# Up-projection residuals split between two engines, a continuous gather and scatter pipeline, a moved down-weight load and a reordered last chunk

A Trainium2 kernel in raw Bass, reviewed for correctness before it was run.

## The reference

~~~python
import numpy as np
import jax
import jax.numpy as jnp
def _softmax(x, axis=-1):
    return jax.nn.softmax(x, axis=axis)
def _gelu(x):
    return jax.nn.gelu(x, approximate=True)
def _silu(x):
    return jax.nn.silu(x)
def _sigmoid(x):
    return jax.nn.sigmoid(x)
def _layernorm(x, axis=-1, eps=1e-05):
    m = jnp.mean(x, axis=axis, keepdims=True)
    v = jnp.var(x, axis=axis, keepdims=True)
    return (x - m) / jnp.sqrt(v + eps)
def _scatter_add(tgt, idx, src, axis=0):
    return tgt.at[idx].add(src)
def _segment_sum(src, seg, n):
    return jax.ops.segment_sum(src, seg, n)
kernel_name = 'mk_adaln_ffn_d1_seqx_r4_86e2f0'
def setup_inputs(seed: int=0):
    np.random.seed(seed)
    _w = jnp.asarray
    def _rec_inputs():
        import jax
        import jax.numpy as jnp
        _rk = jax.random.key(seed)
        x = -7.109e-05 + 0.9999 * jax.random.normal(jax.random.fold_in(_rk, 1), (8, 256, 1024), jnp.float32)
        _lenS = 256 - jax.random.randint(jax.random.fold_in(_rk, 7), (8,), 0, max(1, 256 // 4) + 1, jnp.int32)
        _lenS2 = 256 - jax.random.randint(jax.random.fold_in(_rk, 8), (8,), 0, max(1, 256 // 4) + 1, jnp.int32)
        itok_B_0_15 = jax.random.randint(jax.random.fold_in(_rk, 11), (8,), 0, 16, jnp.int32)
        return (x, itok_B_0_15)
    x, itok_B_0_15 = _rec_inputs()
    def _L0_cond_setup():
        import jax, jax.numpy as jnp
        import numpy as np
        MAX_LORAS = 16
        IN, OUT = (1024, 1024)
        B, S = (8, 512)
        key = jax.random.key(seed)
        k1, k2, k3 = jax.random.split(key, 3)
        x = jax.random.normal(k1, (B, S, IN), dtype=jnp.float32)
        adapter_ids = jax.random.randint(k2, (B,), 0, MAX_LORAS)
        weight = jax.random.normal(k3, (MAX_LORAS, OUT, IN), dtype=jnp.float32) * 0.02
        return {'x': x, 'adapter_ids': adapter_ids, 'weight': weight}
    _L0_cond_all = _L0_cond_setup()
    _L0_cond_in = {k: v for k, v in _L0_cond_all.items() if k in ('weight',)}
    del _L0_cond_all
    def _L0_ffn_setup():
        import jax, jax.numpy as jnp
        import numpy as np
        B, L, H, Dh, M = (4, 512, 16, 64, 256)
        D = H * Dh
        key = jax.random.key(seed)
        kx, ku, kd, kp = jax.random.split(key, 4)
        x = jax.random.normal(kx, (B, L, D), dtype=jnp.float32)
        up = jax.random.normal(ku, (H, Dh, M), dtype=jnp.float32)
        down = jax.random.normal(kd, (H, M, Dh), dtype=jnp.float32)
        perm = jax.random.permutation(kp, D)
        return {'x': x, 'up': up, 'down': down, 'perm': perm}
    _L0_ffn_all = _L0_ffn_setup()
    _L0_ffn_in = {k: v for k, v in _L0_ffn_all.items() if k in ('up', 'down', 'perm')}
    del _L0_ffn_all
    return {'x': x, 'itok_B_0_15': itok_B_0_15, 'L0_cond_weight': _L0_cond_in['weight'], 'L0_ffn_up': _L0_ffn_in['up'], 'L0_ffn_down': _L0_ffn_in['down'], 'L0_ffn_perm': _L0_ffn_in['perm']}
def reference(x, itok_B_0_15, L0_cond_weight, L0_ffn_up, L0_ffn_down, L0_ffn_perm):
    import jax
    import jax.numpy as jnp
    def _L0_cond_ref(x, adapter_ids, weight):
        import jax, jax.numpy as jnp
        import numpy as np
        MAX_LORAS = 16
        IN, OUT = (1024, 1024)
        B, S = (8, 512)
        w = weight[adapter_ids]
        return jnp.einsum('bsi,boi->bso', x, w)
    def _L0_ffn_ref(x, up, down, perm):
        import jax, jax.numpy as jnp
        import numpy as np
        B, L, H, Dh, M = (4, 512, 16, 64, 256)
        D = H * Dh
        b, l, Dm = x.shape
        h, d = (up.shape[0], up.shape[1])
        unperm = jnp.argsort(perm)
        t = x.reshape(b * l, Dm)
        t = t[:, perm]
        t = t.reshape(b * l, h, d)
        t = jnp.einsum('bhd,hdm->bhm', t, up)
        t = jax.nn.gelu(t, approximate=False)
        t = jnp.einsum('bhm,hmd->bhd', t, down)
        t = t.reshape(b * l, h * d)
        t = t[:, unperm]
        out = t.reshape(b, l, Dm)
        return out
    x = x + _L0_ffn_ref(_L0_cond_ref(x, itok_B_0_15, L0_cond_weight), L0_ffn_up, L0_ffn_down, L0_ffn_perm)
    return x
_drawn_inputs = setup_inputs
def setup_inputs(seed=0):
    import zlib
    import numpy as np
    out = dict(_drawn_inputs(seed))
    spreads = {}
    factors = {}
    for name, (base, spread) in spreads.items():
        noise = np.random.default_rng([zlib.crc32(name.encode()), seed]).standard_normal(out[name].shape)
        drawn = base * np.exp(spread * noise) if base else spread * noise
        out[name] = jnp.asarray(drawn.astype(out[name].dtype))
    for name, factor in factors.items():
        out[name] = (out[name] * factor).astype(out[name].dtype)
    return out
~~~

## The kernel before

This version passed the check below.

~~~python
from contextlib import ExitStack
import numpy as np
import concourse.bass as bass
from concourse import mybir
F32 = mybir.dt.float32
F32R = mybir.dt.float32r
I32 = mybir.dt.int32
ALU = mybir.AluOpType
ACT = mybir.ActivationFunctionType
P = 128
B, S, D = 8, 256, 1024
NW = 16
H, DH, M = 16, 64, 256
KT = D // P
OU = 256
OT = OU // P
LPB = D // OU
BC = 2
CH = B // BC
TOK = BC * S
LU = BC * LPB
FU = H // 2
MT = M // P
HALF = KT // 2
PIECES = 4
PK = KT // PIECES
WRAW, WS, XS = 4, 2, 2
TG, SS, HS, XR, YS = 4, 2, 2, 8, 2
LAG = 3
PROLOGUE = [("L", i) for i in range(LU)]
LEAD = 2
BODY = [("L", i) for i in range(LEAD)]
for _i in range(LEAD, LU):
    BODY += [("L", _i), ("F", _i - LEAD)]
BODY += [("F", i) for i in range(LU - LEAD, FU)]
UP_STEPS = (3, 4, 5, 7)
EPILOGUE = [("F", i) for i in range(FU)]
def build(nc, x_cols, x_rows, w, up, down, perm, ids, out_rows):
    y_rows = nc.dram_tensor("y_rows", [CH * D, TOK], F32, kind="Internal").ap()
    ctx = ExitStack()
    with ctx:
        def sb(name, shape, dt):
            return ctx.enter_context(nc.sbuf_tensor(name, shape, dt))
        def pb(name, shape):
            return ctx.enter_context(nc.psum_tensor(name, shape, F32))
        def sem(name):
            return ctx.enter_context(nc.semaphore(name))
        idx = sb("idx", [P, CH, FU], I32)
        w_raw = sb("w_raw", [P, WRAW, KT, OU], F32)
        w_hi = sb("w_hi", [P, WS, KT, OU], F32R)
        w_lo = sb("w_lo", [P, WS, KT, OU], F32R)
        x_raw = sb("x_raw", [P, KT, S], F32)
        x_hi = sb("x_hi", [P, XS, KT, S], F32R)
        x_lo = sb("x_lo", [P, XS, KT, S], F32R)
        up_hi = sb("up_hi", [P, H, M], F32R)
        up_lo = sb("up_lo", [P, H, M], F32R)
        down_sb = sb("down_sb", [P, H, MT, DH], F32)
        y_out = sb("y_out", [P, YS, OT, S], F32)
        t_raw = sb("t_raw", [P, TG, TOK], F32)
        t_split = sb("t_split", [P, SS, 2, TOK], F32R)
        hidden = sb("hidden", [P, HS, 2, MT, TOK], F32)
        rows = sb("rows", [P, XR, TOK], F32)
        up_raw = hidden[:, 0, :, :, :].rearrange("p h m t -> p (h m t)").rearrange("p (h m) -> p h m", h=H // 2)
        ps_y = [pb(f"ps_y{i}", [P, OT, S]) for i in range(2)]
        ps_up = [pb(f"ps_up{i}", [P, MT, TOK]) for i in range(2)]
        ps_dn = [pb(f"ps_dn{i}", [P, TOK]) for i in range(2)]
        perm_in = sem("perm_in")
        w_in = [sem(f"w_in{i}") for i in range(WRAW)]
        x_in = sem("x_in")
        first_w_in = [sem(f"first_w_in{n}") for n in range(PIECES)]
        first_x_in = [sem(f"first_x_in{n}") for n in range(PIECES)]
        up_in = sem("up_in")
        down_in = sem("down_in")
        y_parked = [sem(f"y_parked{i}") for i in range(YS)]
        t_in = [sem(f"t_in{i}") for i in range(TG)]
        rows_in = [sem(f"rows_in{i}") for i in range(XR)]
        out_written = [sem(f"out_written{i}") for i in range(XR)]
        first_w_hi = sem("first_w_hi")
        first_w_lo = sem("first_w_lo")
        first_x_hi = sem("first_x_hi")
        first_x_lo = sem("first_x_lo")
        idx_ready = sem("idx_ready")
        w_hi_done = sem("w_hi_done")
        w_lo_done = sem("w_lo_done")
        x_hi_done = sem("x_hi_done")
        x_lo_done = sem("x_lo_done")
        up_hi_done = sem("up_hi_done")
        up_lo_done = sem("up_lo_done")
        lora_done = sem("lora_done")
        y_copied = sem("y_copied")
        t_hi_done = sem("t_hi_done")
        t_lo_done = sem("t_lo_done")
        up_done = sem("up_done")
        gelu_done = sem("gelu_done")
        down_done = sem("down_done")
        added = sem("added")
        block = ctx.enter_context(nc.Block())
        def over_chunks(eng, steps):
            steps(0, None, True)
            with eng.Fori(1, CH - 1) as c:
                steps(c, c - 1, True)
            steps(CH - 1, CH - 2, False)
            steps(None, CH - 1, False)
        def up_part(n):
            half = n // 2
            below, above = slice(0, DH), slice(DH, P)
            own = (below, above)[half]
            return slice(half * H // 2, (half + 1) * H // 2), own, own if n % 2 == 0 else (above, below)[half]
        def plan(lora, ffn):
            return BODY if lora is not None and ffn is not None else PROLOGUE if ffn is None else EPILOGUE
        @block.sync
        def _(sp):
            def adapter_of(b):
                return sp.value_load(ids[0:1, bass.ds(b, 1)], min_val=0, max_val=NW - 1)
            def load_x(b):
                if isinstance(b, int) and b == 1:
                    sp.wait_ge(first_x_lo, PIECES)
                else:
                    sp.wait_ge(x_lo_done, b - 1)
                sp.dma_start(x_raw[:, :, :], x_cols[bass.ds(b, 1), :, :, :].rearrange("a p k s -> (a p) k s")).then_inc(x_in, 16)
            def load_w(chunk, i, adapter):
                g = LU * chunk + i
                if isinstance(g, int) and g == WRAW:
                    sp.wait_ge(first_w_lo, PIECES)
                elif not isinstance(g, int) or g > WRAW:
                    sp.wait_ge(w_lo_done, 2 * (g - WRAW))
                sp.dma_start(w_raw[:, i % WRAW, :, :],
                             w[bass.ds(adapter * LPB + i % LPB, 1), :, :, :].rearrange("a p k o -> (a p) k o")
                             ).then_inc(w_in[i % WRAW], 16)
            adapter = adapter_of(0)
            for n in range(PIECES):
                k = slice(n * PK, (n + 1) * PK)
                sp.dma_start(w_raw[:, 0, k, :],
                             w[bass.ds(adapter * LPB, 1), :, k, :].rearrange("a p k o -> (a p) k o")).then_inc(first_w_in[n], 16)
            for i in range(1, LPB):
                load_w(0, i, adapter)
            load_x(1)
            adapter = adapter_of(1)
            for i in range(LPB, LU):
                if i == LU - 2:
                    sp.dma_start(up_raw[:, :, :], up).then_inc(up_in, 16)
                load_w(0, i, adapter)
            with sp.Fori(1, CH) as chunk:
                for r in range(BC):
                    load_x(BC * chunk + r)
                    adapter = adapter_of(BC * chunk + r)
                    for i in range(LPB * r, LPB * (r + 1)):
                        load_w(chunk, i, adapter)
        @block.gpsimd
        def _(pool):
            pool.dma_start(idx[:, 0, :], perm).then_inc(perm_in, 16)
            for n in range(PIECES):
                k = slice(n * PK, (n + 1) * PK)
                pool.wait_ge(first_x_hi, n + 1)
                nc.gpsimd.tensor_tensor(x_lo[:, 0, k, :], x_raw[:, k, :], x_hi[:, 0, k, :].bitcast(F32),
                                        ALU.subtract).then_inc(first_x_lo, 1)
            pool.dma_start(down_sb[:, :, :, :], down).then_inc(down_in, 16)
            pool.wait_ge(perm_in, 16)
            for chunk in range(1, CH):
                nc.gpsimd.tensor_scalar(idx[:, chunk, :], idx[:, 0, :], D * chunk, None, ALU.add).then_inc(idx_ready, 1)
            pool.wait_ge(idx_ready, CH - 1)
            for chunk in range(CH):
                def rows_of(i):
                    return bass.IndirectOffsetOnAxis(ap=idx[:, chunk, i:i + 1], axis=0)
                def scatter(i):
                    pool.wait_ge(added, FU * chunk + i + 1)
                    nc.gpsimd.indirect_dma_start(out_rows, rows_of(i), rows[:, i, :], None).then_inc(out_written[i], 16)
                for s in range(YS):
                    pool.wait_ge(y_parked[s], 16 * (LU // YS) * (chunk + 1))
                for i in range(FU):
                    f = FU * chunk + i
                    if f >= TG:
                        pool.wait_ge(t_lo_done, f - TG + 1)
                    nc.gpsimd.indirect_dma_start(t_raw[:, i % TG, :], None, y_rows[0:D * (chunk + 1), :], rows_of(i)).then_inc(t_in[i % TG], 16)
                    if chunk > 0:
                        pool.wait_ge(out_written[i], 16 * chunk)
                    nc.gpsimd.indirect_dma_start(rows[:, i, :], None, x_rows, rows_of(i)).then_inc(rows_in[i], 16)
                    if i >= LAG:
                        scatter(i - LAG)
                for i in range(FU - LAG, FU):
                    scatter(i)
            for s in range(XR):
                pool.wait_ge(out_written[s], 16 * CH)
        @block.scalar
        def _(act):
            def w_high(chunk, i):
                g = LU * chunk + i
                act.wait_ge(w_in[i % WRAW], 16 * ((LU // WRAW) * chunk + i // WRAW + (i % WRAW > 0)))
                if not isinstance(g, int) or g >= WS:
                    act.wait_ge(lora_done, g - WS + 1)
                for n in range(2):
                    k = slice(n * HALF, (n + 1) * HALF)
                    nc.scalar.activation(w_hi[:, i % WS, k, :], w_raw[:, i % WRAW, k, :], ACT.Copy).then_inc(w_hi_done, 1)
            def x_high(b, slot):
                act.wait_ge(x_in, 16 * b)
                if not isinstance(b, int) or b >= XS:
                    act.wait_ge(lora_done, LPB * (b - XS + 1))
                nc.scalar.activation(x_hi[:, slot, :, :], x_raw[:, :, :], ACT.Copy).then_inc(x_hi_done, 1)
            def y_away(chunk, i):
                g = LU * chunk + i
                row, tok = (i % LPB) * OU, (i // LPB) * S
                act.wait_ge(lora_done, g + 1)
                if not isinstance(g, int) or g >= YS:
                    act.wait_ge(y_parked[i % YS], 16 * ((LU // YS) * chunk + i // YS))
                if isinstance(g, int) and g == 0:
                    nc.scalar.activation(y_out[:, 0, 0, :], ps_y[0][:, 0, :], ACT.Copy)
                    nc.scalar.activation(y_out[:, 0, 1, :], ps_dn[0][:, 0:S], ACT.Copy).then_inc(y_copied, 1)
                else:
                    nc.scalar.activation(y_out[:, i % YS, :, :], ps_y[i % 2][:, :, :], ACT.Copy).then_inc(y_copied, 1)
                act.wait_ge(y_copied, g + 1)
                act.dma_start(y_rows[bass.ds(D * chunk + row, OU), tok:tok + S].rearrange("(o p) s -> p o s", o=OT),
                              y_out[:, i % YS, :, :]).then_inc(y_parked[i % YS], 16)
            def t_high(chunk, i):
                act.wait_ge(t_in[i % TG], 16 * ((FU // TG) * chunk + i // TG + 1))
                if i >= SS:
                    act.wait_ge(up_done, 2 * (FU * chunk + i - SS + 1))
                nc.scalar.activation(t_split[0:DH, i % SS, 0, :], t_raw[0:DH, i % TG, :], ACT.Copy).then_inc(t_hi_done, 1)
                nc.scalar.activation(t_split[DH:P, i % SS, 1, :], t_raw[DH:P, i % TG, :], ACT.Copy).then_inc(t_hi_done, 1)
            def gelu(chunk, i):
                if i >= HS:
                    act.wait_ge(down_done, FU * chunk + i - HS + 1)
                elif isinstance(chunk, int):
                    act.wait_ge(down_done, FU * chunk)
                for h in range(2):
                    act.wait_ge(up_done, 2 * (FU * chunk + i) + h + 1)
                    nc.scalar.activation(hidden[:, i % HS, h, :, :], ps_up[h][:, :, :], ACT.Gelu).then_inc(gelu_done, 1)
            for n in range(PIECES):
                k = slice(n * PK, (n + 1) * PK)
                act.dma_start(x_raw[:, k, :], x_cols[0:1, :, k, :].rearrange("a p k s -> (a p) k s")).then_inc(first_x_in[n], 16)
            for n in range(PIECES):
                k = slice(n * PK, (n + 1) * PK)
                act.wait_ge(first_x_in[n], 16)
                nc.scalar.activation(x_hi[:, 0, k, :], x_raw[:, k, :], ACT.Copy).then_inc(first_x_hi, 1)
                act.wait_ge(first_w_in[n], 16)
                nc.scalar.activation(w_hi[:, 0, k, :], w_raw[:, 0, k, :], ACT.Copy).then_inc(first_w_hi, 1)
            def steps(lora, ffn, more):
                if lora is None:
                    t_high(ffn, 0)
                for kind, i in plan(lora, ffn):
                    if kind == "L":
                        if i + 1 < LU:
                            w_high(lora, i + 1)
                        elif more:
                            w_high(lora + 1, 0)
                        if i == 2:
                            x_high(BC * lora + 1, 1)
                        if i == 2 + LPB and more:
                            x_high(BC * lora + 2, 0)
                        if ffn is not None and i == 1:
                            t_high(ffn, 0)
                        y_away(lora, i)
                        if ffn is None and i in UP_STEPS:
                            act.wait_ge(up_in, 16)
                            heads, of, to = up_part(UP_STEPS.index(i))
                            nc.scalar.activation(up_hi[to, heads, :], up_raw[of, :, :], ACT.Copy).then_inc(up_hi_done, 1)
                    else:
                        if i + 1 < FU:
                            t_high(ffn, i + 1)
                        if not isinstance(ffn, int):
                            act.wait_ge(up_lo_done, len(UP_STEPS))
                        gelu(ffn, i)
            over_chunks(act, steps)
        @block.vector
        def _(dve):
            def w_low(chunk, i):
                g = LU * chunk + i
                for n in range(2):
                    k = slice(n * HALF, (n + 1) * HALF)
                    dve.wait_ge(w_hi_done, 2 * (g - 1) + n + 1)
                    nc.vector.tensor_tensor(w_lo[:, i % WS, k, :], w_raw[:, i % WRAW, k, :],
                                            w_hi[:, i % WS, k, :].bitcast(F32), ALU.subtract).then_inc(w_lo_done, 1)
            def x_low(b, slot):
                dve.wait_ge(x_hi_done, b)
                nc.vector.tensor_tensor(x_lo[:, slot, :, :], x_raw[:, :, :], x_hi[:, slot, :, :].bitcast(F32),
                                        ALU.subtract).then_inc(x_lo_done, 1)
            def t_low(chunk, i):
                f = FU * chunk + i
                dve.wait_ge(t_hi_done, 2 * (f + 1))
                nc.vector.tensor_tensor(t_split[DH:P, i % SS, 0, :], t_raw[0:DH, i % TG, :],
                                        t_split[0:DH, i % SS, 0, :].bitcast(F32), ALU.subtract)
                nc.vector.tensor_tensor(t_split[0:DH, i % SS, 1, :], t_raw[DH:P, i % TG, :],
                                        t_split[DH:P, i % SS, 1, :].bitcast(F32), ALU.subtract).then_inc(t_lo_done, 1)
            def add_x(chunk, i):
                f = FU * chunk + i
                dve.wait_ge(rows_in[i], 16 * (chunk + 1))
                dve.wait_ge(down_done, f + 1)
                nc.vector.tensor_tensor(rows[:, i, :], ps_dn[i % 2][:, :], rows[:, i, :], ALU.add).then_inc(added, 1)
            for n in range(PIECES):
                k = slice(n * PK, (n + 1) * PK)
                dve.wait_ge(first_w_hi, n + 1)
                nc.vector.tensor_tensor(w_lo[:, 0, k, :], w_raw[:, 0, k, :], w_hi[:, 0, k, :].bitcast(F32),
                                        ALU.subtract).then_inc(first_w_lo, 1)
            def steps(lora, ffn, more):
                if lora is None:
                    t_low(ffn, 0)
                for kind, i in plan(lora, ffn):
                    if kind == "L":
                        if i + 1 < LU:
                            w_low(lora, i + 1)
                        elif more:
                            w_low(lora + 1, 0)
                        if i == 2:
                            x_low(BC * lora + 1, 1)
                        if i == 2 + LPB and more:
                            x_low(BC * lora + 2, 0)
                        if ffn is not None and i == 1:
                            t_low(ffn, 0)
                        if ffn is None and i in UP_STEPS:
                            n = UP_STEPS.index(i)
                            dve.wait_ge(up_hi_done, n + 1)
                            heads, of, to = up_part(n)
                            nc.vector.tensor_tensor(up_lo[to, heads, :], up_raw[of, :, :], up_hi[of, heads, :].bitcast(F32),
                                                    ALU.subtract).then_inc(up_lo_done, 1)
                    else:
                        if i + 1 < FU:
                            t_low(ffn, i + 1)
                        if i > 0:
                            add_x(ffn, i - 1)
                if ffn is not None:
                    add_x(ffn, FU - 1)
            over_chunks(dve, steps)
        @block.tensor
        def _(pe):
            def first_lora_unit():
                for n in range(PIECES):
                    pe.wait_ge(first_x_lo, n + 1)
                    pe.wait_ge(first_w_lo, n + 1)
                    for o, acc in enumerate((ps_y[0][:, 0, :], ps_dn[0][:, 0:S])):
                        col = slice(o * P, (o + 1) * P)
                        for k in range(n * PK, (n + 1) * PK):
                            nc.tensor.matmul(acc, w_hi[:, 0, k, col], x_hi[:, 0, k, :], start=(k == 0), stop=False)
                            nc.tensor.matmul(acc, w_hi[:, 0, k, col], x_lo[:, 0, k, :], start=False, stop=False)
                            last = nc.tensor.matmul(acc, w_lo[:, 0, k, col], x_hi[:, 0, k, :], start=False, stop=(k == KT - 1))
                last.then_inc(lora_done, 1)
            def lora_unit(chunk, i):
                g = LU * chunk + i
                xs, ws = i // LPB, i % WS
                if i % LPB == 0:
                    pe.wait_ge(x_lo_done, BC * chunk + xs)
                if not isinstance(g, int) or g >= 2:
                    pe.wait_ge(y_copied, g - 1)
                for o in range(OT):
                    col = slice(o * P, (o + 1) * P)
                    for k in range(KT):
                        if o == 0 and k % HALF == 0:
                            pe.wait_ge(w_lo_done, 2 * (g - 1) + k // HALF + 1)
                        acc = ps_y[i % 2][:, o, :]
                        nc.tensor.matmul(acc, w_hi[:, ws, k, col], x_hi[:, xs, k, :], start=(k == 0), stop=False)
                        nc.tensor.matmul(acc, w_hi[:, ws, k, col], x_lo[:, xs, k, :], start=False, stop=False)
                        last = nc.tensor.matmul(acc, w_lo[:, ws, k, col], x_hi[:, xs, k, :], start=False, stop=(k == KT - 1))
                last.then_inc(lora_done, 1)
            def up_unit(chunk, i):
                f = FU * chunk + i
                pe.wait_ge(t_lo_done, f + 1)
                for h in range(2):
                    if i > 0:
                        pe.wait_ge(gelu_done, 2 * (FU * chunk + i - 1) + h + 1)
                    for m in range(MT):
                        col = slice(m * P, (m + 1) * P)
                        nc.tensor.matmul(ps_up[h][:, m, :], up_hi[:, 2 * i + h, col], t_split[:, i % SS, h, :], start=True, stop=False)
                        last = nc.tensor.matmul(ps_up[h][:, m, :], up_lo[:, 2 * i + h, col], t_split[:, i % SS, h, :], start=False, stop=True)
                    last.then_inc(up_done, 1)
            def down_unit(chunk, i):
                f = FU * chunk + i
                pe.wait_ge(gelu_done, 2 * (f + 1))
                if i > 1:
                    pe.wait_ge(added, FU * chunk + i - 1)
                for m in range(MT):
                    for h in range(2):
                        last = nc.tensor.matmul(ps_dn[i % 2][h * DH:(h + 1) * DH, :], down_sb[:, 2 * i + h, m, :],
                                                hidden[:, i % HS, h, m, :], start=(m == 0), stop=(m == MT - 1))
                last.then_inc(down_done, 1)
            def steps(lora, ffn, more):
                for kind, i in plan(lora, ffn):
                    if ffn is None and i == 0:
                        first_lora_unit()
                    elif kind == "L":
                        lora_unit(lora, i)
                    else:
                        up_unit(ffn, i)
                        if i > 0:
                            down_unit(ffn, i - 1)
                if ffn is None:
                    pe.wait_ge(up_lo_done, len(UP_STEPS))
                    pe.wait_ge(down_in, 16)
                else:
                    down_unit(ffn, FU - 1)
            over_chunks(pe, steps)
def kernel(x, itok_B_0_15, L0_cond_weight, L0_ffn_up, L0_ffn_down, L0_ffn_perm):
    import concourse.bacc as bacc
    from concourse.bass_utils import run_bass_kernel_spmd
    x, w = np.asarray(x), np.asarray(L0_cond_weight)
    up, down = np.asarray(L0_ffn_up), np.asarray(L0_ffn_down)
    perm, ids = np.asarray(L0_ffn_perm), np.asarray(itok_B_0_15)
    arrays = {
        "x_cols": x.reshape(B, S, KT, P).transpose(0, 3, 2, 1),
        "x_rows": x.reshape(CH, BC, S, D).transpose(0, 3, 1, 2).reshape(CH * D, TOK),
        "w": w.reshape(NW * LPB, OU, KT, P).transpose(0, 3, 2, 1),
        "up": up.reshape(2, H // 2, DH, M).transpose(0, 2, 1, 3).reshape(P, H // 2, M),
        "down": down.reshape(H, MT, P, DH).transpose(2, 0, 1, 3),
        "perm": perm.reshape(FU, P).T,
        "ids": ids.reshape(1, B),
    }
    arrays = {n: np.ascontiguousarray(a) for n, a in arrays.items()}
    nc = bacc.Bacc("TRN2", target_bir_lowering=False, num_devices=1)
    aps = [nc.dram_tensor(n, a.shape, mybir.dt.from_np(a.dtype), kind="ExternalInput").ap() for n, a in arrays.items()]
    out = nc.dram_tensor("out_rows", [CH * D, TOK], F32, kind="ExternalOutput").ap()
    build(nc, *aps, out)
    got = run_bass_kernel_spmd(nc, [arrays], core_ids=[0]).results[0]["out_rows"]
    return got.reshape(CH, D, BC, S).transpose(0, 2, 3, 1).reshape(B, S, D)
~~~

## The change

The change shortens the critical path at chunk boundaries. The GpSimd queue now runs one flat sequence over all 32 FFN units, so the last scatters of a chunk no longer hold back the first gathers of the next. GpSimd takes the two residual splits of `up` that stay on their own partitions and VectorE keeps the two that move, while the `down` load goes to the sync queue. The first `t` split moves to step `LEAD`, and the last mixed chunk holds four FFN units until its LoRA units are finished.

~~~diff
--- before.py
+++ after.py
@@ -32,9 +32,11 @@
 BODY = [("L", i) for i in range(LEAD)]
 for _i in range(LEAD, LU):
     BODY += [("L", _i), ("F", _i - LEAD)]
 BODY += [("F", i) for i in range(LU - LEAD, FU)]
-UP_STEPS = (3, 4, 5, 7)
+UP_STEPS = (5, 6, 7, 7)
+HELD = 4
+LAST_BODY = [step for step in BODY if step[0] == "L" or step[1] < FU - HELD] + [("F", i) for i in range(FU - HELD, FU)]
 EPILOGUE = [("F", i) for i in range(FU)]
 def build(nc, x_cols, x_rows, w, up, down, perm, ids, out_rows):
     y_rows = nc.dram_tensor("y_rows", [CH * D, TOK], F32, kind="Internal").ap()
     ctx = ExitStack()
@@ -85,8 +87,9 @@
         x_hi_done = sem("x_hi_done")
         x_lo_done = sem("x_lo_done")
         up_hi_done = sem("up_hi_done")
         up_lo_done = sem("up_lo_done")
+        up_lo_moved = sem("up_lo_moved")
         lora_done = sem("lora_done")
         y_copied = sem("y_copied")
         t_hi_done = sem("t_hi_done")
         t_lo_done = sem("t_lo_done")
@@ -106,9 +109,11 @@
             below, above = slice(0, DH), slice(DH, P)
             own = (below, above)[half]
             return slice(half * H // 2, (half + 1) * H // 2), own, own if n % 2 == 0 else (above, below)[half]
         def plan(lora, ffn):
-            return BODY if lora is not None and ffn is not None else PROLOGUE if ffn is None else EPILOGUE
+            if lora is None or ffn is None:
+                return PROLOGUE if ffn is None else EPILOGUE
+            return LAST_BODY if isinstance(lora, int) else BODY
         @block.sync
         def _(sp):
             def adapter_of(b):
                 return sp.value_load(ids[0:1, bass.ds(b, 1)], min_val=0, max_val=NW - 1)
@@ -139,8 +144,9 @@
             for i in range(LPB, LU):
                 if i == LU - 2:
                     sp.dma_start(up_raw[:, :, :], up).then_inc(up_in, 16)
                 load_w(0, i, adapter)
+            sp.dma_start(down_sb[:, :, :, :], down).then_inc(down_in, 16)
             with sp.Fori(1, CH) as chunk:
                 for r in range(BC):
                     load_x(BC * chunk + r)
                     adapter = adapter_of(BC * chunk + r)
@@ -153,33 +159,39 @@
                 k = slice(n * PK, (n + 1) * PK)
                 pool.wait_ge(first_x_hi, n + 1)
                 nc.gpsimd.tensor_tensor(x_lo[:, 0, k, :], x_raw[:, k, :], x_hi[:, 0, k, :].bitcast(F32),
                                         ALU.subtract).then_inc(first_x_lo, 1)
-            pool.dma_start(down_sb[:, :, :, :], down).then_inc(down_in, 16)
             pool.wait_ge(perm_in, 16)
             for chunk in range(1, CH):
                 nc.gpsimd.tensor_scalar(idx[:, chunk, :], idx[:, 0, :], D * chunk, None, ALU.add).then_inc(idx_ready, 1)
             pool.wait_ge(idx_ready, CH - 1)
-            for chunk in range(CH):
-                def rows_of(i):
-                    return bass.IndirectOffsetOnAxis(ap=idx[:, chunk, i:i + 1], axis=0)
-                def scatter(i):
-                    pool.wait_ge(added, FU * chunk + i + 1)
-                    nc.gpsimd.indirect_dma_start(out_rows, rows_of(i), rows[:, i, :], None).then_inc(out_written[i], 16)
-                for s in range(YS):
-                    pool.wait_ge(y_parked[s], 16 * (LU // YS) * (chunk + 1))
-                for i in range(FU):
-                    f = FU * chunk + i
-                    if f >= TG:
-                        pool.wait_ge(t_lo_done, f - TG + 1)
-                    nc.gpsimd.indirect_dma_start(t_raw[:, i % TG, :], None, y_rows[0:D * (chunk + 1), :], rows_of(i)).then_inc(t_in[i % TG], 16)
-                    if chunk > 0:
-                        pool.wait_ge(out_written[i], 16 * chunk)
-                    nc.gpsimd.indirect_dma_start(rows[:, i, :], None, x_rows, rows_of(i)).then_inc(rows_in[i], 16)
-                    if i >= LAG:
-                        scatter(i - LAG)
-                for i in range(FU - LAG, FU):
-                    scatter(i)
+            for n in (0, 2):
+                pool.wait_ge(up_hi_done, n + 1)
+                heads, of, to = up_part(n)
+                nc.gpsimd.tensor_tensor(up_lo[to, heads, :], up_raw[of, :, :], up_hi[of, heads, :].bitcast(F32),
+                                        ALU.subtract).then_inc(up_lo_done, 1)
+            pool.wait_ge(up_lo_done, 2)
+            def rows_of(f):
+                return bass.IndirectOffsetOnAxis(ap=idx[:, f // FU, f % FU:f % FU + 1], axis=0)
+            def scatter(f):
+                pool.wait_ge(added, f + 1)
+                nc.gpsimd.indirect_dma_start(out_rows, rows_of(f), rows[:, f % XR, :], None).then_inc(out_written[f % XR], 16)
+            for f in range(CH * FU):
+                chunk = f // FU
+                if f % FU == 0:
+                    for s in range(YS):
+                        pool.wait_ge(y_parked[s], 16 * (LU // YS) * (chunk + 1))
+                if f >= TG:
+                    pool.wait_ge(t_lo_done, f - TG + 1)
+                nc.gpsimd.indirect_dma_start(t_raw[:, f % TG, :], None, y_rows[0:D * (chunk + 1), :],
+                                             rows_of(f)).then_inc(t_in[f % TG], 16)
+                if f >= XR:
+                    pool.wait_ge(out_written[f % XR], 16 * (f // XR))
+                nc.gpsimd.indirect_dma_start(rows[:, f % XR, :], None, x_rows, rows_of(f)).then_inc(rows_in[f % XR], 16)
+                if f >= LAG:
+                    scatter(f - LAG)
+            for f in range(CH * FU - LAG, CH * FU):
+                scatter(f)
             for s in range(XR):
                 pool.wait_ge(out_written[s], 16 * CH)
         @block.scalar
         def _(act):
@@ -245,20 +257,21 @@
                         if i == 2:
                             x_high(BC * lora + 1, 1)
                         if i == 2 + LPB and more:
                             x_high(BC * lora + 2, 0)
-                        if ffn is not None and i == 1:
+                        if ffn is not None and i == LEAD:
                             t_high(ffn, 0)
                         y_away(lora, i)
-                        if ffn is None and i in UP_STEPS:
+                        for n in [n for n, step in enumerate(UP_STEPS) if ffn is None and step == i]:
                             act.wait_ge(up_in, 16)
-                            heads, of, to = up_part(UP_STEPS.index(i))
+                            heads, of, to = up_part(n)
                             nc.scalar.activation(up_hi[to, heads, :], up_raw[of, :, :], ACT.Copy).then_inc(up_hi_done, 1)
                     else:
                         if i + 1 < FU:
                             t_high(ffn, i + 1)
                         if not isinstance(ffn, int):
-                            act.wait_ge(up_lo_done, len(UP_STEPS))
+                            act.wait_ge(up_lo_done, 2)
+                            act.wait_ge(up_lo_moved, 2)
                         gelu(ffn, i)
             over_chunks(act, steps)
         @block.vector
         def _(dve):
@@ -302,16 +315,16 @@
                         if i == 2:
                             x_low(BC * lora + 1, 1)
                         if i == 2 + LPB and more:
                             x_low(BC * lora + 2, 0)
-                        if ffn is not None and i == 1:
+                        if ffn is not None and i == LEAD:
                             t_low(ffn, 0)
-                        if ffn is None and i in UP_STEPS:
-                            n = UP_STEPS.index(i)
-                            dve.wait_ge(up_hi_done, n + 1)
-                            heads, of, to = up_part(n)
-                            nc.vector.tensor_tensor(up_lo[to, heads, :], up_raw[of, :, :], up_hi[of, heads, :].bitcast(F32),
-                                                    ALU.subtract).then_inc(up_lo_done, 1)
+                        if ffn is None and i == LU - 1:
+                            for n in (1, 3):
+                                dve.wait_ge(up_hi_done, n + 1)
+                                heads, of, to = up_part(n)
+                                nc.vector.tensor_tensor(up_lo[to, heads, :], up_raw[of, :, :],
+                                                        up_hi[of, heads, :].bitcast(F32), ALU.subtract).then_inc(up_lo_moved, 1)
                     else:
                         if i + 1 < FU:
                             t_low(ffn, i + 1)
                         if i > 0:
@@ -380,9 +393,10 @@
                         up_unit(ffn, i)
                         if i > 0:
                             down_unit(ffn, i - 1)
                 if ffn is None:
-                    pe.wait_ge(up_lo_done, len(UP_STEPS))
+                    pe.wait_ge(up_lo_done, 2)
+                    pe.wait_ge(up_lo_moved, 2)
                     pe.wait_ge(down_in, 16)
                 else:
                     down_unit(ffn, FU - 1)
             over_chunks(pe, steps)
~~~

## The check

The check is the build for the chip, then a run in the instruction-level simulator with its race detector on. The run must end, and the outputs must be finite and agree with the reference within bounds. The ways it can end:

A. it passes
B. a data race: two accesses to the same memory (SBUF, PSUM or DRAM) that nothing orders, a PSUM bank conflict among them
C. a semaphore race: a wait that different increments can meet, or an increment or clear that is not ordered with a wait and can change what the wait sees
D. deadlock or hang: instructions wait on each other for ever, whether the build finds the cycle, the simulator stops, or the run times out
E. NaN or inf turns up in an output or on the way
F. wrong values: finite, but they differ from the reference by more than the check allows
G. a read of memory that was never written or still holds another tile's data, or an access out of bounds
H. the build refuses the kernel: no space, an operand or instruction that the hardware rules do not allow, or a check of the builder such as low-precision accumulation
I. the chip stops the program with an error

## The review, before the run

**GpSimd queue, deadlock (riskiest).** `scatter(f - LAG)` now crosses chunks, so at f = 8c the queue waits on `y_parked` for chunk c with three scatters of chunk c-1 (i = 5, 6, 7) still pending.
- No LoRA unit waits on a scatter. `y_away(c, 7)` precedes F5 in `BODY` and F4 in `LAST_BODY`.
- The FFN units ahead of L7 need t gathers only up to i = 5. That gather sits behind `scatter` of i = 1, whose `added` comes at F2.
- At f = 8c+7 the queue waits for i = 4, added at F5, after L7. Only then does it reach the next `y_parked` wait.
- The rows gather f waits for scatter f-8, issued at iteration f-5.
- The t gather at 8c needs `t_lo_done` 8c-3, made at F3.
- In the epilogue, `t_high(3, 0)` needs gather 24. That gather is behind scatter 20, which needs `added` 21 from F5 of the previous plan.

No cycle was found.

**Slots and counts.** `f % XR` equals i and `f % TG` equals `i % TG`, because 8 is a multiple of both.
- `t_in` for f = 24 is awaited at 16*(2*3+0+1) = 112, and that slot's seventh gather supplies it.
- `out_written` is awaited at 16*(f//8) before a rows slot is refilled and at 64 at the end, with four scatters per slot.
- `rows_of(f)` takes the index column of f's own chunk, also for scatters crossing a boundary.
- The `y_rows[0:D * (chunk + 1), :]` window still excludes the chunk being parked.

**up_hi, up_lo, up_raw.** `UP_STEPS = (5, 6, 7, 7)` keeps ScalarE's order n = 0, 1, 2, 3, so the thresholds 1, 3 (GpSimd) and 2, 4 (VectorE) name the right writes.
- For n = 0 and 2, `up_part` gives `to == of`, so GpSimd never moves data across partitions. VectorE does n = 1 and 3.
- The four `up_lo` regions are disjoint: lower/heads 0–7, upper/0–7, upper/8–15, lower/8–15.
- Each engine has its own semaphore, two increments each, so no wait can be met by a mix of engines.
- TensorE waits for both before its first FFN unit. `up_lo_moved` = 2 also implies `up_hi_done` = 4.
- `up_raw` aliases `hidden[:, 0]`. `gelu` waits for both semaphores before overwriting it, so both readers are covered.

**down_sb.** One write on the sync queue follows `load_w(0, 7)`, which needs `w_lo_done` 6. TensorE still waits for `down_in` 16. The shape and layout of the copy are unchanged.

**First t split at `LEAD`.** L2 precedes F0 in both bodies. `t_high(ffn, 0)` has no `up_done` wait, but ScalarE has already run `gelu` for the previous chunk's units 6 and 7, which waited for those matmuls. VectorE's `t_low` follows through `t_hi_done`.

**LAST_BODY.** It holds all eight L and all eight F steps, both in order, and all three compute engines use the same plan. `isinstance(lora, int)` selects it only for chunk 3 with FFN chunk 2, since the loop variable is not an int.
- `hidden` slots are still gated by `down_done`.
- `ps_up` is gated by `gelu_done`, and `ps_y` by `y_copied`.
- `ps_dn` for i = 0 and 1 of a new chunk has no direct wait on `added`. The order comes through `t_lo_done`: `t_low(ffn, 0)` follows the previous `add_x(ffn, FU - 1)` on VectorE, and `up_unit` waits for it.

**Prologue.** VectorE runs `w_low(1, 0)` before its two up waits, so the `w_lo` of chunk 1's first unit is not held by them. From TensorE, ScalarE's L7 needs only lora unit 7, whose `w_low` ran at VectorE's L6.

**Build.** SBUF and PSUM are unchanged and one semaphore is added. GpSimd already wrote an F32R tile (`x_lo`) with the same operation. Starting at partition 64 with 64 partitions is regular.

**Numerics.** The same hi/lo splits feed the same matmul order.

Least trusted: the chunk boundary in the flat GpSimd loop, where the `y_parked` wait precedes three pending scatters. The trace above closes it.

A 91%, B 3%, C 1%, D 2%, E 0.5%, F 1%, G 0.5%, H 1%, I 0%.

Forecast: A.

## The result

The version passed the check.

## An earlier try

An earlier version of this change failed with a semaphore race:

~~~text
SemaphoreRace: Pool (I-328) waits for semaphore $148 up_lo_done >= 2, which can be met by Pool (I-323) (incremented it to 1), DVE (I-1413) (incremented it to 2) and also by Pool (I-323) (incremented it to 1), Pool (I-325) (incremented it to 3): on hardware the wait may pass after either.
~~~

From that version to this one:

~~~diff
--- before.py
+++ after.py
@@ -88,6 +88,7 @@
         x_lo_done = sem("x_lo_done")
         up_hi_done = sem("up_hi_done")
         up_lo_done = sem("up_lo_done")
+        up_lo_moved = sem("up_lo_moved")
         lora_done = sem("lora_done")
         y_copied = sem("y_copied")
         t_hi_done = sem("t_hi_done")
@@ -268,7 +269,8 @@
                         if i + 1 < FU:
                             t_high(ffn, i + 1)
                         if not isinstance(ffn, int):
-                            act.wait_ge(up_lo_done, len(UP_STEPS))
+                            act.wait_ge(up_lo_done, 2)
+                            act.wait_ge(up_lo_moved, 2)
                         gelu(ffn, i)
             over_chunks(act, steps)
         @block.vector
@@ -321,7 +323,7 @@
                                 dve.wait_ge(up_hi_done, n + 1)
                                 heads, of, to = up_part(n)
                                 nc.vector.tensor_tensor(up_lo[to, heads, :], up_raw[of, :, :],
-                                                        up_hi[of, heads, :].bitcast(F32), ALU.subtract).then_inc(up_lo_done, 1)
+                                                        up_hi[of, heads, :].bitcast(F32), ALU.subtract).then_inc(up_lo_moved, 1)
                     else:
                         if i + 1 < FU:
                             t_low(ffn, i + 1)
@@ -392,7 +394,8 @@
                         if i > 0:
                             down_unit(ffn, i - 1)
                 if ffn is None:
-                    pe.wait_ge(up_lo_done, len(UP_STEPS))
+                    pe.wait_ge(up_lo_done, 2)
+                    pe.wait_ge(up_lo_moved, 2)
                     pe.wait_ge(down_in, 16)
                 else:
                     down_unit(ffn, FU - 1)
~~~

## Which parts matter

Each of these was run through the same check:

- the change without its part at lines 143 to 157 (from `with sp.Fori(1, CH) as chunk:`) of the kernel before: passed the check
- the change without its part at lines 162 to 181 (from `for chunk in range(CH):`) of the kernel before: deadlocked ("DeadlockException: Deadlock detected! / simulate(): machine quiescent with 6 timeline(s) still parked — deadlock: /   core 0 I-1443: parked on SemWait { wait: SyncWait { sync_type: semaphore, id: 143, ant_name: Some("w_hi_done"), wait_mode: sem_ge_reg, wait_value: None, wait_reg: Some("DVE_tmp_1440") }, receive_overhead_ns: 7 }")
- the change without its part at lines 306 to 384 (from `if ffn is not None and i == 1:`) of the kernel before: failed with a data race ("RaceCondition: Single-core race (core 0) / WRITE(up_lo) without proper synchronization with prior op WRITE(up_lo) which is DVE instruction #18, but this WRITE is only synchronized with DVE instructions through #15. / Prior Instruction I-1411 : DVE TensorTensor wait:S[up_hi_done]>=1 out=[dt.float32r@up_lo_set:[[4096, 64], [1, 2048]]] in=[dt.float32@hidden_set:[[4096, 64], [1, 2048]], dt.float32@up_hi_set:[[4096, 64], [1, 2048]]] op=AluOpType.subtract  update:S[up_lo_done]++1")

## Why

**Who writes `up_lo`, and which semaphore says so.** The four regions from `up_part(n)` are disjoint.
- GpSimd takes `for n in (0, 2):`, where `to` equals `of`. VectorE takes `for n in (1, 3):`, where the halves are swapped.
- `up_lo_done` rises twice, on GpSimd only. `up_lo_moved` rises twice, on VectorE only.
- So `pool.wait_ge(up_lo_done, 2)` can be met in one way. TensorE and ScalarE wait for both semaphores.

The earlier try decides this point. It had VectorE increment `up_lo_done` too. The detector reported that `up_lo_done >= 2` could be met by GpSimd's first increment and one from VectorE, or by GpSimd's two. A total wait for 4 has no such ambiguity, but the wait for 2 does.

The run without the part at lines 306 to 384 confirms the ownership. The old VectorE code uses `UP_STEPS.index(i)`, which gives n = 0, 1, 2 at steps 5, 6, 7. GpSimd writes n = 0 and 2 as well. The result was a race of two writes to `up_lo`; the prior one is a VectorE subtract behind `S[up_hi_done]>=1`, which is n = 0.

**The repeated 7 in `UP_STEPS`.** ScalarE now lists every n whose step equals i, so step 7 does n = 2 and n = 3. By reading, `index(7)` would always return 2. Then `up_hi_done` would stop at 3 and VectorE's wait for 4 would never pass (not run).

**`up_raw` shares `hidden[:, 0]`.** GpSimd and VectorE both read `up_raw`, and the first `gelu` overwrites it. `act.wait_ge(up_lo_done, 2)` and `act.wait_ge(up_lo_moved, 2)` cover both readers. The same reads are also ordered through TensorE, which waits for both semaphores before the matmuls that raise the first `up_done` that `gelu` needs, so by reading ScalarE's own two waits repeat that order (not run without them).

**GpSimd must do its share.** In the run without the part at lines 162 to 181 the splits n = 0 and 2 are gone, so nothing raises `up_lo_done`.
- At the end of its prologue, after eight LoRA units, TensorE meets `pe.wait_ge(up_lo_done, 2)` and stays there with `lora_done` = 8.
- Later in code order, ScalarE in the loop's first trip reaches `y_away` for g = 8, which needs `lora_done` 9. By then it has finished `w_high(lora, 1)`, so `w_hi_done` is 18.
- VectorE at step 1 runs `w_low(lora, 2)`, which needs `w_hi_done` 19. It waits for ScalarE, which waits for TensorE.

The tool's parked VectorE wait on `w_hi_done` fits this.

**Flat gather and scatter loop.** At f = 8c, for c of 1 or more, GpSimd waits for `y_parked` with three scatters pending.
- Parking chunk c needs L7. The FFN units before L7 need gathers only up to i = 5 in `BODY`, or i = 4 in `LAST_BODY`.
- Gather i = 5 sits behind the scatter of i = 1, whose `added` comes at F2, before L7.
- Reuse of a `rows` slot is ordered by `pool.wait_ge(out_written[f % XR], 16 * (f // XR))`. Scatter f-8 was issued at iteration f-5.

A lag small enough to put a scatter added after L7 in front of a gather needed before L7 would close a cycle (not run).

**First t split and last chunk.** ScalarE reaches `t_high(ffn, 0)` after the previous chunk's `gelu`, which waited for the matmuls that read those slots. All three compute engines take `LAST_BODY` from the same `plan`.

**Down load.** The run without the part at lines 143 to 157 also passed. Its new place is not needed for correctness.

**Not settled.** The deadlocked run lost the GpSimd splits and the flat loop together, so it does not test the flat loop alone. No run isolates `LAST_BODY` or the shift to `LEAD`. The later GpSimd gathers and scatters do not touch `up_lo`, so no run shows what GpSimd's own wait on `up_lo_done` protects.

## On a chip

The pass says nothing of speed: the Trainium skill's "SBUF — State Buffer" page states that a VectorE instruction with two SBUF inputs contends with a GpSimd instruction that reads SBUF, and the `up_lo` splits on the two engines are of that kind. Whether the hi/lo float32r matmuls on silicon stay within the same bounds as in the simulator rests on nothing shown.

## The review in hindsight

The forecast was right. The step that decided it is "Each engine has its own semaphore, two increments each, so no wait can be met by a mix of engines", joined with the finding that the four `up_lo` regions are disjoint. The earlier try failed for want of the first, and the run without the VectorE and TensorE part failed because two engines, VectorE and GpSimd, both wrote the n = 0 region.

The line that `gelu` waits for both semaphores before overwriting `up_raw` is also sound, and so are the traced counts at the chunk boundary.

Two small points remain. The review named the flat GpSimd loop as least trusted, while the failures shown with an explicit cause both lie in the `up_lo` handover. It also did not ask what `pool.wait_ge(up_lo_done, 2)` orders, although that wait is the one the earlier try tripped over.

## What to carry to other kernels

When work that one engine did is divided between two, check every wait on the shared semaphore that asks for less than the total. Such a wait may be met by a mix of increments, and one semaphore per engine rules out a mix of engines. Check also that each index of the divided work has exactly one owner, and that every consumer, including one that overwrites an aliased input, is ordered after both owners. If one side's share is left out, the stop may be reported at an engine several waits away.
